# Adaptive-norm transformer block: biased causal attention, ReLU MLP, top-four gated experts

A Trainium2 kernel in Tile, and a series of changes to it. Each change is traced through the code, then its result is given.

The kernel handles 16 sequences of 256 tokens by 128 features in eight groups of two. Four Python generators, `prepare`, `front`, `back` and `experts`, are interleaved by the `due` list, which fixes the order in which instructions stand in the code. `front` does the first norm, the projections and the attention, `back` the output projection, the MLP, the second norm and the gating, and `experts` the expert products and the store. PSUM is divided into two `misc` banks, four `pg` banks, one `pv` and one `po`. Waits between engines follow from the reads and writes of each tile, and a new tile of a tag waits for a released slot.

## The inputs

The reference program's inputs, by name, type and shape:

~~~text
L0_attn_x: float32 [16, 256, 128]
L0_attn_ln1_w: float32 [128]
L0_attn_Wq: float32 [128, 128]
L0_attn_Wk: float32 [128, 128]
L0_attn_Wv: float32 [128, 128]
L0_attn_rel_bias: float32 [32, 16]
L0_attn_scale: float32 [16]
L0_attn_Wo: float32 [128, 128]
L0_attn_ln2_w: float32 [128]
L0_attn_W1: float32 [128, 512]
L0_attn_W2: float32 [512, 128]
L0_ffn_gate_w: float32 [32, 128]
L0_ffn_w1: float32 [32, 128, 96]
L0_ffn_w3: float32 [32, 128, 96]
L0_ffn_w2: float32 [32, 96, 128]
L0_ffn_e_bias: float32 [32]
L0_c: float32 [16, 128]
L0_wmod: float32 [128, 768]
~~~

## The kernel

This version passes the check below.

~~~python
from contextlib import ExitStack
import concourse.bass as bass
import concourse.tile as tile
from concourse import mybir
from concourse.masks import make_identity
from concourse._compat import with_exitstack
F32 = mybir.dt.float32
F32R = mybir.dt.float32r
AF = mybir.ActivationFunctionType
ALU = mybir.AluOpType
AX = mybir.AxisListType
P = 128
LN_EPS = 1e-5
RMS_EPS = 1e-6
KQ_EPS = 1e-6
TOPK = 4
PAD = -3.3e38
TAKEN = -3.0e38
PAR = dict(
    misc=2, psc=0, pg=4, pe=5, sv=1, cb=3, a=6, late=4, nf=47.0, nb=19.0, ne=28.0, lag_b=1.0, lag_e=1.6,
    lf=1.0, lb=0.5, le=0.9,
    prep0=0.1, prep=0.03, prep1=0.0, ones=0, shift=0.0, qk4=2, a1=1, half=2, st=2, x=3,
)
def bucket_ranges(n_buckets, max_distance, longest):
    exact = n_buckets // 2
    ratio = max_distance // exact
    los = list(range(exact))
    for b in range(exact, n_buckets):
        d = exact
        while d**exact < ratio ** (b - exact) * exact**exact:
            d += 1
        los.append(d)
    his = los[1:] + [longest]
    return [(lo, min(hi, longest)) for lo, hi in zip(los, his)]
@with_exitstack
def adaln_block(
    ctx: ExitStack,
    tc: tile.TileContext,
    x: bass.AP,
    ln1_w: bass.AP,
    Wq: bass.AP,
    Wk: bass.AP,
    Wv: bass.AP,
    rel_bias: bass.AP,
    scale: bass.AP,
    Wo: bass.AP,
    ln2_w: bass.AP,
    W1: bass.AP,
    W2: bass.AP,
    gate_w: bass.AP,
    w1: bass.AP,
    w3: bass.AP,
    w2: bass.AP,
    e_bias: bass.AP,
    c: bass.AP,
    wmod: bass.AP,
    out: bass.AP,
):
    nc = tc.nc
    B, S, E = x.shape
    H = scale.shape[0]
    D = E // H
    NB = rel_bias.shape[0]
    HID = W1.shape[1]
    NH = HID // P
    NE, _, I = w1.shape
    JE, IB = 4, 32
    NEG, NIB = NE // JE, I // IB
    BG = 2
    sizes = [1] * PAR["ones"] + [BG] * ((B - PAR["ones"]) // BG)
    sizes += [1] * (B - sum(sizes))
    NG = len(sizes)
    first = [sum(sizes[:g]) for g in range(NG)]
    TS = S // P
    MT = BG * TS
    HG = 4
    NHG = H // HG
    VW = 32
    GL = 3 * P - 1
    xf = x.rearrange("b s e -> (b s) e")
    of = out.rearrange("b s e -> (b s) e")
    const = ctx.enter_context(tc.tile_pool(name="const", bufs=1))
    dram = ctx.enter_context(tc.tile_pool(name="dram", bufs=1, space=bass.MemoryType.DRAM))
    dram2 = ctx.enter_context(tc.tile_pool(name="dram2", bufs=2, space=bass.MemoryType.DRAM))
    io = ctx.enter_context(tc.tile_pool(name="io", bufs=PAR["x"]))
    wk = ctx.enter_context(tc.tile_pool(name="wk", bufs=1))
    st = ctx.enter_context(tc.tile_pool(name="st", bufs=1))
    pp = ctx.enter_context(tc.tile_pool(name="pp", bufs=2))
    ps_m = None
    if PAR["misc"]:
        ps_m = ctx.enter_context(tc.tile_pool(name="ps_m", bufs=PAR["misc"], space=bass.MemoryType.PSUM))
    ps_s = None
    if PAR["psc"]:
        ps_s = ctx.enter_context(tc.tile_pool(name="ps_s", bufs=PAR["psc"], space=bass.MemoryType.PSUM))
    ps_v = ctx.enter_context(tc.tile_pool(name="ps_v", bufs=1, space=bass.MemoryType.PSUM))
    ps_g = ctx.enter_context(tc.tile_pool(name="ps_g", bufs=PAR["pg"], space=bass.MemoryType.PSUM))
    ps_o = ctx.enter_context(tc.tile_pool(name="ps_o", bufs=1, space=bass.MemoryType.PSUM))
    def misc():
        return (ps_m or ps_g).tile([P, 512], F32, tag="misc" if ps_m else "pg", name="misc")
    setup = ctx.enter_context(ExitStack())
    once = setup.enter_context(tc.tile_pool(name="once", bufs=1))
    def load(out, in_):
        tc.keep_in_program_order(nc.sync.dma_start(out=out, in_=in_))
    def rows(g):
        return slice(first[g] * S, (first[g] + sizes[g]) * S)
    def load_x(g):
        t = io.tile([P, sizes[g] * TS, E], F32, tag="x", name="x_sb")
        load(out=t, in_=xf[rows(g), :].rearrange("(i p) e -> p i e", p=P))
        return t
    c_sb = once.tile([B, E], F32, name="c_sb")
    load(out=c_sb, in_=c)
    wmod_sb = wk.tile([P, 6 * E], F32, tag="a1", name="wmod_sb", bufs=PAR["a1"])
    load(out=wmod_sb[:, : 3 * E], in_=wmod[:, : 3 * E])
    xs = {0: load_x(0)}
    ln1_col = const.tile([P, 1], F32, name="ln1_col")
    load(out=ln1_col, in_=ln1_w.rearrange("(e o) -> e o", o=1))
    wqkv = once.tile([P, 3, E], F32, name="wqkv")
    for n, w in enumerate((Wq, Wk, Wv)):
        nc.sync.dma_start(out=wqkv[:, n, :], in_=w)
    rb_sb = once.tile([NB, H], F32, name="rb_sb")
    load(out=rb_sb, in_=rel_bias)
    scale_col = once.tile([H, 1], F32, name="scale_col")
    load(out=scale_col, in_=scale.rearrange("(h o) -> h o", o=1))
    scale_bc = const.tile([P, H], F32, name="scale_bc")
    load(out=scale_bc, in_=scale.partition_broadcast(P))
    ident = const.tile([P, P], F32, name="ident")
    make_identity(nc, ident)
    def split_parts(name, src, pool=const):
        hi, lo = (pool.tile(list(src.shape), F32R, name=f"{name}_{part}") for part in ("hi", "lo"))
        tc.keep_in_program_order(nc.scalar.copy(hi, src))
        tc.keep_in_program_order(nc.vector.tensor_tensor(lo, src, hi.bitcast(F32), ALU.subtract))
        return hi, lo
    def product(out, lhs, rhs):
        (lh, ll), (rh, rl) = lhs, rhs
        nc.tensor.matmul(out, ll, rh, start=True, stop=False)
        nc.tensor.matmul(out, lh, rl, start=False, stop=False)
        nc.tensor.matmul(out, lh, rh, start=False, stop=True)
    def filled(shape, value, name, pool=const):
        t = pool.tile(shape, F32, name=name)
        nc.vector.memset(t, value)
        return t
    eps_kq = filled([P, 1], KQ_EPS, "eps_kq")
    ones_col = filled([P, 1], 1.0, "ones_col")
    minus_half = filled([P, MT], -0.5, "minus_half")
    va = filled([P, MT, H * (D + 1) + VW - D - 1], 1.0, "va")
    vh = va[:, :, : H * (D + 1)].rearrange("p i (h v) -> p i h v", v=D + 1)
    qk4s = []
    for n in range(PAR["qk4"]):
        t = const.tile([P, 2, H, 4, D], F32R, name=f"qk4_{n}")
        nc.vector.memset(t.bitcast(F32), 0.0)
        qk4s.append(t)
    ident_r = const.tile([P, P], F32R, name="ident_r")
    nc.vector.tensor_copy(ident_r, ident)
    sc = once.tile([B, E], F32, name="sc")
    nc.scalar.activation(sc, c_sb, AF.Tanh, scale=0.5)
    nc.vector.scalar_tensor_tensor(sc, sc, 1.0, c_sb, ALU.add, ALU.mult)
    nc.vector.tensor_scalar(sc, sc, 0.5, None, ALU.mult)
    pt = misc()
    nc.tensor.transpose(pt[:, :B], sc, ident[:B, :B])
    scT = once.tile([P, B], F32, name="scT")
    nc.vector.tensor_copy(scT, pt[:, :B])
    def clamp_gain(dst, src):
        sign = once.tile(list(src.shape), F32, tag="sign", name="sign")
        nc.vector.tensor_scalar(sign, src, 0.0, 2.0, ALU.is_ge, ALU.mult)
        size = once.tile(list(src.shape), F32, tag="size", name="size")
        nc.vector.tensor_scalar(size, src, -1.0, None, ALU.mult)
        nc.vector.tensor_tensor(size, size, src, ALU.max)
        nc.vector.tensor_scalar(size, size, 0.25, None, ALU.max)
        nc.vector.scalar_tensor_tensor(dst, sign, -1.0, size, ALU.add, ALU.mult)
    mods = {}
    mods[0] = wk.tile([P, sizes[0], 3, E], F32, tag="mod", name="mod", bufs=3)
    for b in range(sizes[0]):
        pt = misc()
        nc.tensor.matmul(
            pt[:, : 3 * E], scT[:, b : b + 1].to_broadcast([P, P]), wmod_sb[:, : 3 * E], start=True, stop=True
        )
        m = mods[0][:, b]
        nc.vector.tensor_copy(m[:, 0, :], pt[:, :E])
        nc.vector.tensor_scalar(m[:, 1, :], pt[:, E : 2 * E], 1.0, None, ALU.add)
        clamp_gain(m[:, 2, :], pt[:, 2 * E : 3 * E])
    mod_a = once.tile([B, 3, E], F32, name="mod_a")
    pt = misc()
    nc.tensor.matmul(pt[:B, : 3 * E], scT, wmod_sb[:, : 3 * E], start=True, stop=True)
    nc.vector.tensor_copy(mod_a.rearrange("b k e -> b (k e)"), pt[:B, : 3 * E])
    nc.vector.tensor_scalar(mod_a[:, 1, :], mod_a[:, 1, :], 1.0, None, ALU.add)
    clamp_gain(mod_a[:, 2, :], mod_a[:, 2, :])
    mod_d = dram.tile([1, B * 3 * E], F32, name="mod_d")
    load(
        out=mod_d.rearrange("o (b e) -> (o b) e", b=B), in_=mod_a.rearrange("b k e -> b (k e)")
    )
    def load_mod(g):
        mods[g] = wk.tile([P, sizes[g], 3, E], F32, tag="mod", name="mod", bufs=3)
        load(
            out=mods[g].rearrange("p b k e -> p (b k e)"),
            in_=mod_d[:, first[g] * 3 * E : (first[g] + sizes[g]) * 3 * E].to_broadcast([P, sizes[g] * 3 * E]),
        )
    wqkv_r = split_parts("wqkv", wqkv.rearrange("p n e -> p (n e)"))
    w1a_r = []
    rbT = once.tile([H, NB], F32, name="rbT")
    pt = misc()
    nc.tensor.transpose(pt[:H, :NB], rb_sb, ident[:NB, :NB])
    nc.scalar.activation(rbT, pt[:H, :NB], AF.Exp, scale=scale_col)
    by_dist = once.tile([H, GL], F32, name="by_dist")
    nc.vector.memset(by_dist[:, S - 1 :], 0.0)
    ranges = bucket_ranges(NB, 128, S)
    single = [b for b, (lo, hi) in enumerate(ranges) if hi == lo + 1 == b + 1][-1]
    nc.vector.tensor_copy(by_dist[:, S - 1 - single : S - 1], rbT[:, single:0:-1])
    for b, (lo, hi) in enumerate(ranges):
        if b > single and hi > lo:
            nc.vector.tensor_copy(by_dist[:, S - hi : S - lo], rbT[:, b : b + 1].to_broadcast([H, hi - lo]))
    dist_d = dram.tile([H, GL], F32, name="dist_d")
    load(out=dist_d, in_=by_dist)
    eb = const.tile([P, H, S], F32, name="eb")
    src = dist_d[:, :]
    revs = []
    for n in range(TS):
        rev = wk.tile([P, H, P], F32, tag="qkT", name="rev", bufs=2)
        load(
            out=rev, in_=bass.AP(src.tensor, src.offset + (TS - 1 - n) * P, [[1, P], [GL, H], [1, P]])
        )
        revs.append(rev)
    xs[1] = load_x(1)
    wo_sb = const.tile([P, E], F32, name="wo_sb")
    load(out=wo_sb, in_=Wo)
    ln2_col = const.tile([P, 1], F32, name="ln2_col")
    load(out=ln2_col, in_=ln2_w.rearrange("(e o) -> e o", o=1))
    w1a_sb = once.tile([P, HID], F32, name="w1a_sb")
    load(out=w1a_sb, in_=W1)
    w2a_sb = const.tile([P, NH, E], F32, name="w2a_sb")
    load(out=w2a_sb, in_=W2.rearrange("(n p) e -> p n e", p=P))
    load(out=wmod_sb[:, 3 * E :], in_=wmod[:, 3 * E :])
    gate_sb = once.tile([NE, E], F32, name="gate_sb")
    load(out=gate_sb, in_=gate_w)
    ebias_bc = const.tile([P, NE], F32, name="ebias_bc")
    load(out=ebias_bc, in_=e_bias.partition_broadcast(P))
    staged = {}
    SE = 8
    def load_w13(k):
        for name, w in (("w1", w1), ("w3", w3)):
            staged[name, k] = once.tile([P, SE, I], F32, tag="staged", name=f"{name}_staged", bufs=2 * PAR["st"])
            load(staged[name, k], w[k : k + SE].rearrange("e h i -> h e i"))
    for k in range(0, PAR["st"] * SE, SE):
        load_w13(k)
    w2_sb = const.tile([P, NEG, NIB, E], F32, name="w2_sb")
    w2v = w2.rearrange("(g j) (n i) h -> j n i g h", j=JE, i=IB)
    for j in range(JE):
        for n in range(NIB):
            load(out=w2_sb[j * IB : (j + 1) * IB, :, n, :], in_=w2v[j, n])
    mod_f = const.tile([P, 3, B], F32, name="mod_f")
    gateT = const.tile([P, NE], F32, name="gateT")
    w1_sb, w3_sb = (
        [const.tile([P, NEG, NIB, P], F32R, name=f"{name}_{part}") for part in ("hi", "lo")] for name in ("w1", "w3")
    )
    def prepare():
        for n in range(TS):
            tc.keep_in_program_order(
                nc.vector.tensor_copy(eb[:, :, n * P : (n + 1) * P], revs[n][:, :, ::-1])
            )
            yield
        pt = misc()
        for k in range(3):
            nc.tensor.matmul(
                pt[:, k * B : (k + 1) * B], wmod_sb[:, (3 + k) * E : (4 + k) * E], scT, start=True, stop=True
            )
        nc.vector.tensor_copy(mod_f.rearrange("p k b -> p (k b)"), pt[:, : 3 * B])
        nc.vector.tensor_scalar(mod_f[:, 1, :], mod_f[:, 1, :], 1.0, None, ALU.add)
        clamp_gain(mod_f[:, 2, :], mod_f[:, 2, :])
        yield
        pt = misc()
        nc.tensor.transpose(pt[:, :NE], gate_sb, ident[:NE, :NE])
        nc.vector.tensor_copy(gateT, pt[:, :NE])
        w1a_r.extend(split_parts("w1a", w1a_sb))
        yield
        for eg in range(NEG):
            for name, (hi, lo) in (("w1", w1_sb), ("w3", w3_sb)):
                e0 = eg * JE % SE
                by_unit = staged[name, eg * JE - e0][:, e0 : e0 + JE, :].rearrange("p j (n i) -> p j n i", i=IB)
                h_out = hi[:, eg].rearrange("p n (j i) -> p j n i", i=IB)
                l_out = lo[:, eg].rearrange("p n (j i) -> p j n i", i=IB)
                tc.keep_in_program_order(nc.scalar.copy(h_out, by_unit))
                tc.keep_in_program_order(
                    nc.gpsimd.tensor_tensor(l_out, by_unit, h_out.bitcast(F32), ALU.subtract)
                )
                yield
            if (eg + 1) * JE % SE == 0 and (eg + 1) * JE + (PAR["st"] - 1) * SE < NE:
                load_w13((eg + 1) * JE + (PAR["st"] - 1) * SE)
        setup.close()
    def rsqrt(src, eps, name):
        shape = list(src.shape)
        r = st.tile(shape, F32, tag=f"r_{name}", name=f"r_{name}")
        nc.vector.tensor_scalar(r, src, eps, None, ALU.add)
        nc.gpsimd.tensor_tensor(r, r, minus_half[:, : shape[1]], ALU.pow)
        return r
    def ln_stats(src, name):
        NT = src.shape[1]
        s6 = st.tile([P, NT, 6], F32, tag=f"s6_{name}", name=f"s6_{name}")
        mv = st.tile([P, NT, 2], F32, tag=f"mv_{name}", name=f"mv_{name}")
        for i in range(NT):
            nc.vector.bn_stats(s6[:, i, :], src[:, i, :])
            nc.vector.bn_aggr(mv[:, i, :], s6[:, i, :])
        return mv, rsqrt(mv[:, :, 1], LN_EPS, name)
    def mean_square_r(src, name):
        NT = src.shape[1]
        ss = st.tile([P, NT], F32, tag=f"ss_{name}", name=f"ss_{name}")
        for i in range(NT):
            sq = st.tile([P, E], F32, tag="sq_junk", name="sq_junk")
            nc.scalar.activation(sq, src[:, i, :], AF.Square, scale=E**-0.5, accum_out=ss[:, i : i + 1])
        return rsqrt(ss, RMS_EPS, name)
    def transposed(src):
        pt = misc()
        for i in range(src.shape[1]):
            nc.tensor.transpose(pt[:, i * P : (i + 1) * P], src[:, i, :], ident)
        return pt
    def scaled_parts(src, scale, name):
        hi, lo = (wk.tile(list(src.shape), F32R, tag=f"{name}_{part}", name=f"{name}_{part}") for part in ("hi", "lo"))
        nc.scalar.activation(hi, src, AF.Copy, scale=scale)
        nc.vector.scalar_tensor_tensor(lo, src, scale, hi.bitcast(F32), ALU.mult, ALU.subtract)
        return hi, lo
    fronts, passed = {}, {}
    def front(g):
        x_sb = xs.pop(g)
        mod = mods.pop(g)
        NT = sizes[g] * TS
        T = NT * P
        if g + 1 < NG:
            load_mod(g + 1)
        if g and g + 1 < NG:
            xs[g + 1] = load_x(g + 1)
        mv, rstd = ln_stats(x_sb, "ln1")
        yield 1
        h = wk.tile([P, NT, E], F32, tag="h", name="h", bufs=2)
        for i in range(NT):
            b = i // TS
            nc.vector.scalar_tensor_tensor(
                h[:, i, :], x_sb[:, i, :], mv[:, i, 0:1], mod[:, b, 1, :], ALU.subtract, ALU.mult
            )
            nc.vector.scalar_tensor_tensor(
                h[:, i, :], h[:, i, :], rstd[:, i : i + 1], mod[:, b, 0, :], ALU.mult, ALU.add
            )
        yield 1
        r1 = mean_square_r(h, "rms1")
        pt = transposed(h)
        hT = scaled_parts(pt[:, :T], ln1_col, "hT")
        yield 1
        qk = wk.tile([P, NT, 2 * H, D], F32, tag="qk", name="qk")
        ss = st.tile([P, NT, 2 * H], F32, tag="ss_kq", name="ss_kq")
        for i in range(NT):
            pt = misc()
            product(pt[:, : 3 * E], [t[:, i * P : (i + 1) * P] for t in hT], wqkv_r)
            nc.scalar.activation(
                qk[:, i].rearrange("p h d -> p (h d)"), pt[:, : 2 * E], AF.Copy, scale=r1[:, i : i + 1]
            )
            nc.vector.tensor_scalar_mul(
                vh[:, i, :, :D], pt[:, 2 * E : 3 * E].rearrange("p (h d) -> p h d", d=D), r1[:, i : i + 1]
            )
            sq = wk.tile([P, 2 * H, D], F32, tag="sq", name="sq", bufs=2)
            nc.gpsimd.tensor_tensor(sq, qk[:, i], qk[:, i], ALU.mult)
            yield 1
            nc.vector.tensor_reduce(ss[:, i], sq, AX.X, ALU.add)
        qkf = qk.rearrange("p i h d -> p (i h) d")
        yield 1
        rkq = st.tile([P, NT, 2 * H], F32, tag="rkq", name="rkq")
        nc.scalar.activation(rkq, ss, AF.Sqrt, bias=eps_kq)
        yield 1
        nc.vector.reciprocal(rkq, rkq)
        nc.vector.tensor_tensor(
            rkq[:, :, :H], rkq[:, :, :H], scale_bc[:, None, :].to_broadcast([P, NT, H]), ALU.mult
        )
        nc.vector.tensor_tensor(
            qkf, qkf, rkq.rearrange("p i h -> p (i h)")[:, :, None].to_broadcast([P, NT * 2 * H, D]), ALU.mult
        )
        yield 1
        qkTs = {}
        def split(i):
            qk4 = qk4s[i % PAR["qk4"]]
            src = qk[:, i].rearrange("p (n h) d -> p n h d", n=2)
            nc.scalar.copy(qk4[:, 0, :, 0:2, :], src[:, 0, :, None, :].to_broadcast([P, H, 2, D]))
            nc.scalar.copy(qk4[:, 1, :, 0:3:2, :], src[:, 1, :, None, :].to_broadcast([P, H, 2, D]))
            for n, at in ((0, 2), (1, 1)):
                nc.vector.tensor_tensor(
                    qk4[:, n, :, at, :], src[:, n], qk4[:, n, :, 0, :].bitcast(F32), ALU.subtract
                )
        def turn(i, n):
            b = i // TS
            if b not in qkTs:
                qkTs[b] = wk.tile([P, 2, NHG, S], F32R, tag="qkT", name="qkT", bufs=2)
            pt = misc()
            for hg in range(NHG):
                nc.tensor.matmul(
                    pt[:, hg * P : (hg + 1) * P],
                    qk4s[i % PAR["qk4"]][:, n, hg * HG : (hg + 1) * HG].rearrange("p h c d -> p (h c d)"), ident_r,
                    start=True, stop=True,
                )
            nc.scalar.copy(
                qkTs[b][:, n, :, (i % TS) * P : (i % TS + 1) * P], pt.rearrange("p (g t) -> p g t", t=P)
            )
        yn = wk.tile([P, NT, H, D], F32, tag="yn", name="yn")
        ebv = eb.rearrange("p (g r) q -> p r g q", r=HG)
        def weights(b, rg, kt, hgs):
            nq = S - kt * P
            rows = slice(rg * 4 * D, (rg + 1) * 4 * D)
            ps = (ps_s or ps_g).tile([P, 512], F32, tag="psc" if ps_s else "pg", name="psc")
            for a, hg in enumerate(hgs):
                nc.tensor.matmul(
                    ps[:, a * nq : (a + 1) * nq], qkTs[b][rows, 1, hg, kt * P : (kt + 1) * P],
                    qkTs[b][rows, 0, hg, S - nq :], start=True, stop=True,
                )
            nc.scalar.activation(ps, ps, AF.Exp)
            pe = pp.tile([P, len(hgs), nq], F32, tag="pe", name="pe", bufs=PAR["pe"])
            nc.vector.tensor_tensor(
                pe, ps.rearrange("p (a q) -> p a q", q=nq), ebv[:, rg, hgs[0] : hgs[-1] + 1, :nq], ALU.mult
            )
            return pe
        def values(b, rg, pv, p0, p1):
            for hg in range(NHG):
                c0 = (hg * HG + rg) * (D + 1)
                nc.tensor.matmul(
                    pv[hg * VW : (hg + 1) * VW, rg % 2], va[:, b * TS, c0 : c0 + VW], p0[hg // 2][:, hg % 2, :],
                    start=True, stop=False,
                )
            for hg in range(NHG):
                c0 = (hg * HG + rg) * (D + 1)
                nc.tensor.matmul(
                    pv[hg * VW : (hg + 1) * VW, rg % 2, P:], va[:, b * TS + 1, c0 : c0 + VW], p1[:, hg, :],
                    start=False, stop=True,
                )
        def divided(b, rg, sv):
            pt = misc()
            ptv = pt.rearrange("p (i n h v) -> p i n h v", i=TS, n=2, v=VW)
            for i in range(TS):
                for n in range(2):
                    nc.tensor.transpose(
                        pt[:, (2 * i + n) * P : (2 * i + n + 1) * P], sv[:, n, i * P : (i + 1) * P], ident
                    )
            rs = st.tile([P, TS, 2, NHG], F32, tag="rs", name="rs")
            nc.vector.tensor_scalar(rs, ptv[:, :, :, :, D], 1e-36, None, ALU.max)
            nc.vector.reciprocal(rs, rs)
            for i in range(TS):
                heads = yn[:, b * TS + i].rearrange("p (g r) d -> p r g d", r=HG)
                nc.vector.tensor_tensor(
                    heads[:, rg - 1 : rg + 1], ptv[:, i, :, :, :D],
                    rs[:, i, :, :, None].to_broadcast([P, 2, NHG, D]), ALU.mult,
                )
        for i in range(TS):
            split(i)
            yield 1
            turn(i, 0)
            yield 0.5
            turn(i, 1)
            yield 0.5
        ahead = [(split, (i,)) if n < 0 else (turn, (i, n)) for i in range(TS, NT) for n in (-1, 0, 1)]
        todo = []
        for b in range(sizes[g]):
            for rg in range(HG):
                p0 = []
                for n in range(2):
                    p0.append(weights(b, rg, 0, (2 * n, 2 * n + 1)))
                    yield 0.7
                    if ahead:
                        f, a = ahead.pop(0)
                        f(*a)
                        yield 0.7
                    if todo:
                        f, a = todo.pop(0)
                        f(*a)
                        yield 0.7
                p1 = weights(b, rg, 1, range(NHG))
                yield 0.7
                if todo:
                    f, a = todo.pop(0)
                    f(*a)
                    yield 0.7
                if rg % 2 == 0:
                    pv = ps_v.tile([P, 2, S], F32, tag="pv", name="pv")
                todo.append((values, (b, rg, pv, p0, p1)))
                if rg % 2:
                    def saved(b, rg, pv):
                        sv = pp.tile([P, 2, S], F32, tag="sv", name="sv", bufs=PAR["sv"])
                        nc.scalar.copy(sv, pv)
                        todo.append((divided, (b, rg, sv)))
                    todo.append((saved, (b, rg, pv)))
        while todo:
            f, a = todo.pop(0)
            f(*a)
            yield 0.7
        pt = misc()
        for kt in range(TS):
            for b in range(sizes[g]):
                nc.tensor.matmul(
                    pt[b * VW : b * VW + 1, :E], ones_col, vh[:, b * TS + kt, :, :D], start=(kt == 0), stop=(kt == TS - 1)
                )
        for b in range(sizes[g]):
            nc.vector.tensor_scalar_mul(
                yn[:1, b * TS].rearrange("p h d -> p (h d)"), pt[b * VW : b * VW + 1, :E], 1.0 / S
            )
        fronts[g] = x_sb, mod, h, yn
        yield 1
    def temp(name, shape):
        return wk.tile(shape, F32, tag="half", name=name, bufs=PAR["half"])
    def back(g):
        x_sb, mod, h, yn = fronts.pop(g)
        NT = sizes[g] * TS
        T = NT * P
        pt = transposed(yn.rearrange("p i h d -> p i (h d)"))
        yT = temp("yT", [P, T])
        nc.scalar.copy(yT, pt[:, :T])
        yield 1
        pt = misc()
        for i in range(NT):
            nc.tensor.matmul(pt[:, i * E : (i + 1) * E], yT[:, i * P : (i + 1) * P], wo_sb, start=True, stop=True)
        y = temp("y", [P, NT, E])
        nc.vector.tensor_tensor(
            y.rearrange("p i e -> p (i e)"), pt[:, :T], h.rearrange("p i e -> p (i e)"), ALU.add
        )
        yield 1
        pt = transposed(y)
        zT = scaled_parts(pt[:, :T], ln2_col, "zT")
        r2 = mean_square_r(y, "rms2")
        yield 1
        x2 = temp("x2", [P, NT, E])
        for b in range(sizes[g]):
            a1 = wk.tile([P, NH, S], F32, tag="a1", name="a1", bufs=PAR["a1"])
            for n in range(0, NH, 2):
                pt = misc()
                for k in range(2):
                    product(
                        pt[:, k * S : (k + 1) * S], [t[:, (n + k) * P : (n + k + 1) * P] for t in w1a_r],
                        [t[:, b * S : (b + 1) * S] for t in zT],
                    )
                nc.scalar.activation(a1[:, n : n + 2, :].rearrange("p n t -> p (n t)"), pt, AF.Relu)
                yield 1
            pt = misc()
            for i in range(TS):
                for n in range(NH):
                    nc.tensor.matmul(
                        pt[:, i * E : (i + 1) * E], a1[:, n, i * P : (i + 1) * P], w2a_sb[:, n, :],
                        start=(n == 0), stop=(n == NH - 1),
                    )
            part = x2[:, b * TS : (b + 1) * TS, :]
            for i in range(TS):
                t = b * TS + i
                nc.vector.scalar_tensor_tensor(
                    x2[:, t, :], pt[:, i * E : (i + 1) * E], r2[:, t : t + 1], y[:, t, :], ALU.mult, ALU.add
                )
            nc.vector.tensor_tensor(part, part, mod[:, b, 2:3, :].to_broadcast([P, TS, E]), ALU.mult)
            yield 1
        nc.vector.tensor_tensor(x_sb, x2, x_sb, ALU.add)
        x2 = x_sb
        mv, rstd = ln_stats(x2, "ln2")
        yield 1
        xh = temp("xh", [P, NT, E])
        for i in range(NT):
            nc.vector.tensor_scalar(
                xh[:, i, :], x2[:, i, :], mv[:, i, 0:1], rstd[:, i : i + 1], ALU.subtract, ALU.mult
            )
        yield 0.5
        pt = transposed(xh)
        h2T = temp("h2T", [P, T])
        for b in range(sizes[g]):
            n = first[g] + b
            nc.scalar.activation(
                h2T[:, b * S : (b + 1) * S], pt[:, b * S : (b + 1) * S], AF.Identity,
                bias=mod_f[:, 0, n : n + 1], scale=mod_f[:, 1, n : n + 1],
            )
        h2h = wk.tile([P, T], F32R, tag="h2h", name="h2h", bufs=2)
        nc.scalar.copy(h2h, h2T)
        h2l = wk.tile([P, T], F32R, tag="h2l", name="h2l", bufs=2)
        nc.vector.tensor_tensor(h2l, h2T, h2h.bitcast(F32), ALU.subtract)
        yield 1
        pt = misc()
        for i in range(NT):
            nc.tensor.matmul(pt[:, i * NE : (i + 1) * NE], h2T[:, i * P : (i + 1) * P], gateT, start=True, stop=True)
        s = st.tile([P, NT, NE], F32, tag="s", name="s")
        sf = s.rearrange("p i e -> p (i e)")
        nc.scalar.activation(sf, pt[:, : NT * NE], AF.Exp, scale=-1.0)
        nc.vector.tensor_scalar(sf, sf, 1.0, None, ALU.add)
        nc.vector.reciprocal(sf, sf)
        v = st.tile([P, NT, NE + 4], F32, tag="v", name="v")
        nc.gpsimd.memset(v[:, :, NE:], PAD)
        nc.vector.tensor_tensor(v[:, :, :NE], s, ebias_bc[:, None, :].to_broadcast([P, NT, NE]), ALU.add)
        yield 1
        top = st.tile([P, NT, 8], F32, tag="top", name="top")
        for i in range(NT):
            nc.vector.max(top[:, i, :], v[:, i, :])
        nc.vector.memset(top[:, :, TOPK:], PAD)
        vr = st.tile([P, NT, NE + 4], F32, tag="vr", name="vr")
        for i in range(NT):
            nc.vector.match_replace(vr[:, i, :], top[:, i, :], v[:, i, :], TAKEN)
        yield 1
        sel_s = st.tile([P, NT, NE], F32, tag="sel_s", name="sel_s")
        nc.vector.tensor_tensor(sel_s, v[:, :, :NE], vr[:, :, :NE], ALU.not_equal)
        nc.vector.tensor_tensor(sel_s, sel_s, s, ALU.mult)
        tot = st.tile([P, NT], F32, tag="tot", name="tot")
        nc.vector.tensor_reduce(tot, sel_s, AX.X, ALU.add)
        nc.vector.reciprocal(tot, tot)
        nc.vector.tensor_scalar(tot, tot, 0.5, None, ALU.mult)
        nc.vector.tensor_tensor(sel_s, sel_s, tot[:, :, None].to_broadcast([P, NT, NE]), ALU.mult)
        yield 1
        pt = misc()
        for i in range(NT):
            nc.tensor.transpose(pt[:NE, i * P : (i + 1) * P], sel_s[:, i, :], ident)
        cT = temp("cT", [NE, T])
        nc.scalar.copy(cT, pt[:NE, :T])
        cd = dram2.tile([NE, T], F32, tag="cd", name="cd")
        nc.sync.dma_start(out=cd, in_=cT)
        passed[g] = x2, (h2h, h2l), cd
        yield 1
    ex = []
    def experts(g):
        x2, h2, cd = passed.pop(g)
        NT = sizes[g] * TS
        T = NT * P
        if not ex:
            ex.append(ctx.enter_context(tc.tile_pool(name="ex", bufs=2)))
        cbs = []
        def load_cb():
            if len(cbs) < NEG:
                eg = len(cbs)
                cb = ex[0].tile([P, T], F32, tag="cb", name="cb", bufs=PAR["cb"])
                for j in range(JE):
                    nc.sync.dma_start(
                        out=cb[j * IB : (j + 1) * IB, :], in_=cd[eg * JE + j : eg * JE + j + 1, :].to_broadcast([IB, T])
                    )
                cbs.append(cb)
        for _ in range(PAR["cb"] - 1):
            load_cb()
        po = ps_o.tile([P, 512], F32, tag="po", name="po")[:, :T]
        chunks = [(eg, n) for eg in range(NEG) for n in range(NIB)]
        late = []
        def hidden(w, eg, n, name):
            p = ps_g.tile([P, 512], F32, tag="pg", name=name)[:, :T]
            product(p, [t[:, eg, n, :] for t in w], h2)
            return p
        def down():
            k, a = late.pop(0)
            eg, n = chunks[k]
            nc.tensor.matmul(po, w2_sb[:, eg, n, :], a, start=(k == 0), stop=(k == len(chunks) - 1))
        for k, (eg, n) in enumerate(chunks):
            if n == 0 and k:
                load_cb()
            pg = hidden(w1_sb, eg, n, "pg")
            a = ex[0].tile([P, T], F32, tag="a", name="a", bufs=PAR["a"])
            nc.scalar.activation(a, pg, AF.Tanh, scale=0.5)
            nc.vector.scalar_tensor_tensor(a, a, 1.0, pg, ALU.add, ALU.mult)
            yield 0.5
            pu = hidden(w3_sb, eg, n, "pu")
            nc.vector.tensor_tensor(a, a, pu, ALU.mult)
            nc.gpsimd.tensor_tensor(a, a, cbs[eg], ALU.mult)
            late.append((k, a))
            if len(late) > PAR["late"]:
                down()
            yield 0.5
        while late:
            down()
            yield 0.5
        oT = ex[0].tile([P, T], F32, tag="a", name="oT", bufs=PAR["a"])
        for b in range(sizes[g]):
            nc.vector.tensor_scalar_mul(
                oT[:, b * S : (b + 1) * S], po[:, b * S : (b + 1) * S], mod_f[:, 2, first[g] + b : first[g] + b + 1]
            )
        yield 0.5
        pt = transposed(oT.rearrange("p (i t) -> p i t", t=P))
        nc.vector.tensor_tensor(
            x2.rearrange("p i e -> p (i e)"), pt[:, :T], x2.rearrange("p i e -> p (i e)"), ALU.add
        )
        nc.sync.dma_start(out=of[rows(g), :].rearrange("(i p) e -> p i e", p=P), in_=x2)
        yield 1
    def stream(part, needs, lag, length, steps):
        for g in range(NG):
            size = sizes[g] / BG
            start = first[g] / BG + lag - (PAR["shift"] if g == 0 else 0)
            done = late = 0.0
            while needs is not None and g not in needs:
                yield start + late
                late += 0.01
            gen = part(g)
            while True:
                yield start + max(late, length * size * done / steps)
                step = next(gen, 0)
                if step == 0:
                    break
                done += step / (size if part is not experts else 1)
    def once_prepared():
        gen = prepare()
        k = 0
        while True:
            yield PAR["prep0"] + PAR["prep"] * k + (k > 1) * PAR["prep1"]
            if next(gen, gen) is gen:
                break
            k += 1
    streams = [
        once_prepared(), stream(front, None, 0.0, PAR["lf"], PAR["nf"]),
        stream(back, fronts, PAR["lag_b"], PAR["lb"], PAR["nb"]),
        stream(experts, passed, PAR["lag_e"], PAR["le"], PAR["ne"]),
    ]
    due = [next(s) for s in streams]
    while min(due) < 1e9:
        n = due.index(min(due))
        due[n] = next(streams[n], 1e9)
_INS = [
    "L0_attn_x", "L0_attn_ln1_w", "L0_attn_Wq", "L0_attn_Wk", "L0_attn_Wv", "L0_attn_rel_bias",
    "L0_attn_scale", "L0_attn_Wo", "L0_attn_ln2_w", "L0_attn_W1", "L0_attn_W2", "L0_ffn_gate_w",
    "L0_ffn_w1", "L0_ffn_w3", "L0_ffn_w2", "L0_ffn_e_bias", "L0_c", "L0_wmod",
]
_OUTS = [((16, 256, 128), "float32")]
def kernel(**inputs):
    import numpy as _np
    import concourse.bacc as _bacc
    import concourse.tile as _tile
    from concourse import mybir as _mybir
    from concourse.bass_utils import run_bass_kernel_spmd as _run
    nc = _bacc.Bacc("TRN2", target_bir_lowering=False, num_devices=1)
    arrays, args = {}, []
    for name in _INS:
        a = _np.ascontiguousarray(inputs[name])
        arrays[f"in_{name}_dram"] = a
        args.append(nc.dram_tensor(f"in_{name}_dram", a.shape, _mybir.dt.from_np(a.dtype), kind="ExternalInput").ap())
    for i, (shape, dtype) in enumerate(_OUTS):
        dt = _mybir.dt.from_np(_np.dtype(dtype))
        args.append(nc.dram_tensor(f"out_{i}_dram", shape, dt, kind="ExternalOutput").ap())
    with _tile.TileContext(nc) as tc:
        adaln_block(tc, *args)
    r = _run(nc, [arrays], core_ids=[0])
    got = tuple(r.results[0][f"out_{i}_dram"] for i in range(len(_OUTS)))
    return got[0]
~~~

## The check

Each version is built for the chip and then run in the instruction-level simulator with its race detector on. The run must end, and the outputs must be finite and agree with the reference within bounds. A version can fail by a data race (a PSUM bank conflict among them), a semaphore race, a deadlock, NaN or inf, wrong values, a read of memory that it has not written, or a refusal by the build. The simulator fills memory that was never written with NaN and refuses most reads of bytes that still belong to an earlier tile. Tile gives a tile its slot at its first write; tiles of one tag take their slots in the order in which the code first writes them, while other ready work may be reordered; a deadlock over slots is found when the kernel is built.

## Change 1, to the kernel above

~~~diff
--- before.py
+++ after.py
@@ -188,12 +188,19 @@
     load(
         out=mod_d.rearrange("o (b e) -> (o b) e", b=B), in_=mod_a.rearrange("b k e -> b (k e)")
     )
+    mod_v = mod_d.rearrange("o (b f) -> o b f", b=B)
     def load_mod(g):
-        mods[g] = wk.tile([P, sizes[g], 3, E], F32, tag="mod", name="mod", bufs=3)
+        mods[g] = wk.tile([P, sizes[g], 2, E], F32, tag="mod", name="mod")
         load(
-            out=mods[g].rearrange("p b k e -> p (b k e)"),
-            in_=mod_d[:, first[g] * 3 * E : (first[g] + sizes[g]) * 3 * E].to_broadcast([P, sizes[g] * 3 * E]),
+            out=mods[g].rearrange("p b k e -> p b (k e)"),
+            in_=mod_v[:, first[g] : first[g] + sizes[g], : 2 * E].to_broadcast([P, sizes[g], 2 * E]),
         )
+    def load_gain(g):
+        gain = wk.tile([P, sizes[g], E], F32, tag="gain", name="gain", bufs=2)
+        load(
+            out=gain, in_=mod_v[:, first[g] : first[g] + sizes[g], 2 * E :].to_broadcast([P, sizes[g], E])
+        )
+        return gain
     wqkv_r = split_parts("wqkv", wqkv.rearrange("p n e -> p (n e)"))
     w1a_r = []
     rbT = once.tile([H, NB], F32, name="rbT")
@@ -241,16 +248,21 @@
             load(staged[name, k], w[k : k + SE].rearrange("e h i -> h e i"))
     for k in range(0, PAR["st"] * SE, SE):
         load_w13(k)
-    w2_sb = const.tile([P, NEG, NIB, E], F32, name="w2_sb")
+    w2_st = {}
     w2v = w2.rearrange("(g j) (n i) h -> j n i g h", j=JE, i=IB)
-    for j in range(JE):
-        for n in range(NIB):
-            load(out=w2_sb[j * IB : (j + 1) * IB, :, n, :], in_=w2v[j, n])
+    SG = 4
+    def load_w2(eg):
+        w2_st[eg] = once.tile([P, SG, NIB, E], F32, tag="w2_st", name="w2_st")
+        for j in range(JE):
+            for n in range(NIB):
+                load(out=w2_st[eg][j * IB : (j + 1) * IB, :, n, :], in_=w2v[j, n, :, eg : eg + SG])
+    load_w2(0)
     mod_f = const.tile([P, 3, B], F32, name="mod_f")
     gateT = const.tile([P, NE], F32, name="gateT")
     w1_sb, w3_sb = (
         [const.tile([P, NEG, NIB, P], F32R, name=f"{name}_{part}") for part in ("hi", "lo")] for name in ("w1", "w3")
     )
+    w2_sb = [const.tile([P, NEG, NIB, E], F32R, name=f"w2_{part}") for part in ("hi", "lo")]
     def prepare():
         for n in range(TS):
             tc.keep_in_program_order(
~~~

The change loads two modulation rows per later group into `mod`, adds a `load_gain` helper, stages `w2` through `w2_st`, and rebinds `w2_sb` as a list of F32R tiles. Two things are to be checked: whether `down` indexes `w2_sb` validly and reads bytes already written, and whether the read `mod[:, b, 2:3, :]` in `back` lies inside the tile that `load_mod` makes.

`down` indexes `w2_sb[:, eg, n, :]`, and `w2_sb` is now a Python list of two tiles. A list takes no tuple index, so the first `down` would fail. `load_mod` makes `[P, sizes[g], 2, E]`, rows 0 and 1, while `back` reads `mod[:, b, 2:3, :]`, which is row 2 and lies outside that tile for every group from 1 on. Both are faults, but a third place is met earlier.

`mods[0]` is made in `wk` with `tag="mod"` and `bufs=3`. The call in `load_mod` keeps pool and tag and gives no count, so it takes that of `wk`, which is opened with `bufs=1`. Tiles of one tag share one set of slots, and here that set would have to be three and one.

The first due times are 0.1 for `prepare`, 0.0 for `front`, 1.0 for `back` and 1.6 for `experts`. `front(0)` runs first and, with eight groups, calls `load_mod(1)` at once. The build refuses that `mod` tile before `back` or `experts` begins.

Verdict: the build refuses it.

Result: the version was refused by the build.

~~~text
AssertionError: In a pool, same tags must have the same bufs, align_bytes and offset, but bufs 1 != 3 or align_bytes 32 != 32 or offset None != None for mod
  line 711, in adaln_block: due[n] = next(streams[n], 1e9)
  line 691, in stream: step = next(gen, 0)
  line 338, in front: load_mod(g + 1)
  line 193, in load_mod: mods[g] = wk.tile([P, sizes[g], 2, E], F32, tag="mod", name="mod")
~~~

## Change 2, to the kernel above

~~~diff
--- before.py
+++ after.py
@@ -17,9 +17,9 @@
 PAD = -3.3e38
 TAKEN = -3.0e38
 PAR = dict(
-    misc=2, psc=0, pg=4, pe=5, sv=1, cb=3, a=6, late=4, nf=47.0, nb=19.0, ne=28.0, lag_b=1.0, lag_e=1.6,
-    lf=1.0, lb=0.5, le=0.9,
-    prep0=0.1, prep=0.03, prep1=0.0, ones=0, shift=0.0, qk4=2, a1=1, half=2, st=2, x=3,
+    misc=0, psc=0, pg=6, pe=5, sv=2, cb=3, a=6, late=5, nf=47.0, nb=19.0, ne=28.0, lag_b=1.0, lag_e=1.6,
+    lf=1.05, lb=0.6, le=0.95,
+    prep0=0.14, prep=0.03, prep1=0.0, ones=0, va_act=1, o_act=1, eb_pool=(), x2_pool=0, lo_pool=(0, 1), h_pool=0, shift_e=0.0, shift_b=0.0, qk4=2, a1=1, half=2, st=2, x=3,
 )
 def bucket_ranges(n_buckets, max_distance, longest):
     exact = n_buckets // 2
@@ -251,6 +251,7 @@
     w1_sb, w3_sb = (
         [const.tile([P, NEG, NIB, P], F32R, name=f"{name}_{part}") for part in ("hi", "lo")] for name in ("w1", "w3")
     )
+    prepared = []
     def prepare():
         for n in range(TS):
             tc.keep_in_program_order(
@@ -285,6 +286,7 @@
             if (eg + 1) * JE % SE == 0 and (eg + 1) * JE + (PAR["st"] - 1) * SE < NE:
                 load_w13((eg + 1) * JE + (PAR["st"] - 1) * SE)
         setup.close()
+        prepared.append(True)
     def rsqrt(src, eps, name):
         shape = list(src.shape)
         r = st.tile(shape, F32, tag=f"r_{name}", name=f"r_{name}")
@@ -331,7 +333,7 @@
         h = wk.tile([P, NT, E], F32, tag="h", name="h", bufs=2)
         for i in range(NT):
             b = i // TS
-            nc.vector.scalar_tensor_tensor(
+            (nc.gpsimd if PAR["h_pool"] else nc.vector).scalar_tensor_tensor(
                 h[:, i, :], x_sb[:, i, :], mv[:, i, 0:1], mod[:, b, 1, :], ALU.subtract, ALU.mult
             )
             nc.vector.scalar_tensor_tensor(
@@ -350,9 +352,11 @@
             nc.scalar.activation(
                 qk[:, i].rearrange("p h d -> p (h d)"), pt[:, : 2 * E], AF.Copy, scale=r1[:, i : i + 1]
             )
-            nc.vector.tensor_scalar_mul(
-                vh[:, i, :, :D], pt[:, 2 * E : 3 * E].rearrange("p (h d) -> p h d", d=D), r1[:, i : i + 1]
-            )
+            v_in = pt[:, 2 * E : 3 * E].rearrange("p (h d) -> p h d", d=D)
+            if PAR["va_act"]:
+                nc.scalar.activation(vh[:, i, :, :D], v_in, AF.Copy, scale=r1[:, i : i + 1])
+            else:
+                nc.vector.tensor_scalar_mul(vh[:, i, :, :D], v_in, r1[:, i : i + 1])
             sq = wk.tile([P, 2 * H, D], F32, tag="sq", name="sq", bufs=2)
             nc.gpsimd.tensor_tensor(sq, qk[:, i], qk[:, i], ALU.mult)
             yield 1
@@ -377,7 +381,7 @@
             nc.scalar.copy(qk4[:, 0, :, 0:2, :], src[:, 0, :, None, :].to_broadcast([P, H, 2, D]))
             nc.scalar.copy(qk4[:, 1, :, 0:3:2, :], src[:, 1, :, None, :].to_broadcast([P, H, 2, D]))
             for n, at in ((0, 2), (1, 1)):
-                nc.vector.tensor_tensor(
+                (nc.gpsimd if n in PAR["lo_pool"] else nc.vector).tensor_tensor(
                     qk4[:, n, :, at, :], src[:, n], qk4[:, n, :, 0, :].bitcast(F32), ALU.subtract
                 )
         def turn(i, n):
@@ -405,11 +409,14 @@
                     ps[:, a * nq : (a + 1) * nq], qkTs[b][rows, 1, hg, kt * P : (kt + 1) * P],
                     qkTs[b][rows, 0, hg, S - nq :], start=True, stop=True,
                 )
-            nc.scalar.activation(ps, ps, AF.Exp)
             pe = pp.tile([P, len(hgs), nq], F32, tag="pe", name="pe", bufs=PAR["pe"])
-            nc.vector.tensor_tensor(
-                pe, ps.rearrange("p (a q) -> p a q", q=nq), ebv[:, rg, hgs[0] : hgs[-1] + 1, :nq], ALU.mult
-            )
+            bias = ebv[:, rg, hgs[0] : hgs[-1] + 1, :nq]
+            if kt and rg in PAR["eb_pool"]:
+                nc.scalar.activation(pe.rearrange("p a q -> p (a q)"), ps, AF.Exp)
+                nc.gpsimd.tensor_tensor(pe, pe, bias, ALU.mult)
+            else:
+                nc.scalar.activation(ps, ps, AF.Exp)
+                nc.vector.tensor_tensor(pe, ps.rearrange("p (a q) -> p a q", q=nq), bias, ALU.mult)
             return pe
         def values(b, rg, pv, p0, p1):
             for hg in range(NHG):
@@ -542,9 +549,9 @@
                 nc.vector.scalar_tensor_tensor(
                     x2[:, t, :], pt[:, i * E : (i + 1) * E], r2[:, t : t + 1], y[:, t, :], ALU.mult, ALU.add
                 )
-            nc.vector.tensor_tensor(part, part, mod[:, b, 2:3, :].to_broadcast([P, TS, E]), ALU.mult)
+            (nc.gpsimd if PAR["x2_pool"] else nc.vector).tensor_tensor(part, part, mod[:, b, 2:3, :].to_broadcast([P, TS, E]), ALU.mult)
             yield 1
-        nc.vector.tensor_tensor(x_sb, x2, x_sb, ALU.add)
+        (nc.gpsimd if PAR["x2_pool"] else nc.vector).tensor_tensor(x_sb, x2, x_sb, ALU.add)
         x2 = x_sb
         mv, rstd = ln_stats(x2, "ln2")
         yield 1
@@ -655,7 +662,7 @@
             yield 0.5
         oT = ex[0].tile([P, T], F32, tag="a", name="oT", bufs=PAR["a"])
         for b in range(sizes[g]):
-            nc.vector.tensor_scalar_mul(
+            (nc.scalar.mul if PAR["o_act"] else nc.vector.tensor_scalar_mul)(
                 oT[:, b * S : (b + 1) * S], po[:, b * S : (b + 1) * S], mod_f[:, 2, first[g] + b : first[g] + b + 1]
             )
         yield 0.5
@@ -668,14 +675,18 @@
     def stream(part, needs, lag, length, steps):
         for g in range(NG):
             size = sizes[g] / BG
-            start = first[g] / BG + lag - (PAR["shift"] if g == 0 else 0)
+            early = 0.0
+            if g == 0:
+                early = PAR["shift_e"] if part is experts else PAR["shift_b"] if part is back else 0.0
+            start = first[g] / BG + lag - early
+            length_g = length * size + early
             done = late = 0.0
-            while needs is not None and g not in needs:
+            while needs is not None and (g not in needs or part is experts and not prepared):
                 yield start + late
                 late += 0.01
             gen = part(g)
             while True:
-                yield start + max(late, length * size * done / steps)
+                yield start + max(late, length_g * done / steps)
                 step = next(gen, 0)
                 if step == 0:
                     break
~~~

The change merges the `misc` PSUM tiles into a six-slot `pg` tag, retunes `PAR`, adds engine switches, and gates `experts` on `prepared`. Two things are to be checked: whether every `pg` tile can be released without waiting on a later first write of that tag, and whether the `a` tiles held in `late` leave a slot for the next chunk and `oT`.

With `misc=0` and `psc=0` every `misc`, `psc`, `pg` and `pu` tile takes tag `pg`, one bank each; six slots with `pv` and `po` make eight banks. `ps` is read by the exponential and the multiply into `pe` inside `weights`, `pg` is read twice before `pu` is made, and each `pt` is read before its generator yields. The readers' own slots come free earlier in the code: with five `pe` slots, `values` for `rg` 0 stands between the fourth and sixth `pe`. The first `divided` of `front(g)` writes `yn` 26.6 steps in, due g + 0.59, while `back(g - 1)` reads the old `yn` near g + 0.05. No release waits on a later `pg`.

`late` reaches six entries at chunk 5, and `down()` then reads chunk 0's `a` before chunk 6 writes one. At most five of six slots are held at each new `a`. `while late` runs the remaining `down` calls before `oT`, so a slot is free. The `prepared` gate puts `setup.close()` before `ex` opens.

Verdict: it passes the check.

Result: the version passed the check.

## Change 3, on top of change 2

~~~diff
--- before.py
+++ after.py
@@ -515,7 +515,7 @@
         pt = misc()
         for i in range(NT):
             nc.tensor.matmul(pt[:, i * E : (i + 1) * E], yT[:, i * P : (i + 1) * P], wo_sb, start=True, stop=True)
-        y = temp("y", [P, NT, E])
+        y = h
         nc.vector.tensor_tensor(
             y.rearrange("p i e -> p (i e)"), pt[:, :T], h.rearrange("p i e -> p (i e)"), ALU.add
         )
@@ -524,7 +524,7 @@
         zT = scaled_parts(pt[:, :T], ln2_col, "zT")
         r2 = mean_square_r(y, "rms2")
         yield 1
-        x2 = temp("x2", [P, NT, E])
+        x2 = y
         for b in range(sizes[g]):
             a1 = wk.tile([P, NH, S], F32, tag="a1", name="a1", bufs=PAR["a1"])
             for n in range(0, NH, 2):
~~~

The change makes `y` and `x2` in `back` names for the tile `h` instead of separate `half` tiles. Two things are to be checked: whether every read of the old value of `h` or `y` precedes the in-place write that replaces it, and whether the longer life of `h` lets the two `h` slots serve later `front` calls without a cycle.

In `front`, `mean_square_r(h, "rms1")` and `transposed(h)` read `h` before `fronts[g]` hands it on. In `back` the add takes `pt` and `h` and writes the same elements it reads. `transposed(y)` and `mean_square_r(y, "rms2")` then read all four rows; `zT` is taken from the transposes' `pt`, and `r2` is a tile of its own. After them each `scalar_tensor_tensor` reads `y[:, t, :]` and writes `x2[:, t, :]`, the same row. Sequence 0 writes rows 0 and 1, sequence 1 rows 2 and 3, so no row is replaced while its old value is still needed. All accesses are to one tile, so the waits keep this order.

The last read of `h` is now the add into `x_sb`. With `bufs=2`, group g + 2 takes the slot of group g. `stream` counts `back` as `nb=19.0` steps over `lb=0.6` from `lag_b=1.0`, so it lies between due g + 1 and g + 1.6, and `front(g + 2)` is not due before g + 2. The release stands before the reuse in the code, and no circle forms.

Verdict: it passes the check.

Result: the version passed the check.

## Change 4, on top of change 2

~~~diff
--- before.py
+++ after.py
@@ -662,7 +662,7 @@
             yield 0.5
         oT = ex[0].tile([P, T], F32, tag="a", name="oT", bufs=PAR["a"])
         for b in range(sizes[g]):
-            (nc.scalar.mul if PAR["o_act"] else nc.vector.tensor_scalar_mul)(
+            nc.vector.tensor_scalar_mul(
                 oT[:, b * S : (b + 1) * S], po[:, b * S : (b + 1) * S], mod_f[:, 2, first[g] + b : first[g] + b + 1]
             )
         yield 0.5
~~~

The change computes `oT` with `nc.vector.tensor_scalar_mul` in every case, dropping the `o_act` choice of the Scalar engine. Two things are to be checked: whether each slice of `po` is read after its last accumulating matmul and before the next group overwrites it, and whether the `mod_f` column is applied as a per-partition scalar matching sequence `first[g] + b`.

Each `down` adds one matmul into `po`, with `start` only at `k == 0`. `while late: down()` empties the list before `oT` is made, so both slices are read after the last matmul in the code, and the read of `po` carries the wait. The Trainium skill's page "PSUM — Partial Sum Buffer" says that a starting matmul clears the accumulate bits of its whole bank on the 32-partition quadrants it writes; `po` has its bank to itself, so the sum is complete. The next group's `po` belongs to a generator that `stream` makes after this one ends, and its first matmul needs the slot that the two reads release.

`w2_sb[:, eg, n, :]` puts the 128 features on the partitions of `po`, and columns `b * S : (b + 1) * S` are sequence `first[g] + b`. `mod_f` has features on partitions and sequences in its last dimension, so the slice is [P, 1], one gain per feature. `tensor_scalar_mul` applies it per partition, with `po` its only tensor input from PSUM. The `prepared` gate puts the writes of `mod_f` first.

Verdict: it passes the check.

Result: the version passed the check.
